# A change to a kernel

A Trainium2 kernel in Tile for eight cores. Each change is traced through the code before it is run; then its result is given, and at the end why.

## The inputs

From the reference program:

~~~python
kernel_name = 'mk_seq_postln_d1_jaxref_r8_59decb'
_drawn_inputs = setup_float32
def setup_float32(seed: int=0):
    np.random.seed(seed)
    _w = jnp.asarray
    def _L0_attn_setup():
        import jax, jax.numpy as jnp
        import numpy as np
        B, T, D = (2, 256, 512)
        H, KVH = (32, 8)
        HD = D // H
        key = jax.random.key(0)
        ks = jax.random.split(key, 5)
        s = 0.02
        return {'x': jax.random.normal(ks[0], (B, T, D), dtype=jnp.float32), 'Wq': jax.random.normal(ks[1], (D, D), dtype=jnp.float32) * s, 'bq': jnp.zeros((D,), dtype=jnp.float32), 'Wk': jax.random.normal(ks[2], (D, KVH * HD), dtype=jnp.float32) * s, 'bk': jnp.zeros((KVH * HD,), dtype=jnp.float32), 'Wv': jax.random.normal(ks[3], (D, KVH * HD), dtype=jnp.float32) * s, 'bv': jnp.zeros((KVH * HD,), dtype=jnp.float32), 'Wo': jax.random.normal(ks[4], (D, D), dtype=jnp.float32) * s, 'bo': jnp.zeros((D,), dtype=jnp.float32)}
    _L0_attn_in = _L0_attn_setup()
    def _L0_ffn_setup():
        import jax, jax.numpy as jnp
        import numpy as np
        HIDDEN = 512
        INTER = 1376
        def _ternary_quantize(w):
            scale = jnp.mean(jnp.abs(w))
            return jnp.clip(jnp.round(w / scale), -1.0, 1.0) * scale
        key = jax.random.key(0)
        kx, kg, ku, kd = jax.random.split(key, 4)
        x = jax.random.normal(kx, (2, 256, HIDDEN), dtype=jnp.float32)
        w_gate = _ternary_quantize(jax.random.normal(kg, (INTER, HIDDEN), dtype=jnp.float32) * 0.02)
        w_up = _ternary_quantize(jax.random.normal(ku, (INTER, HIDDEN), dtype=jnp.float32) * 0.02)
        w_down = _ternary_quantize(jax.random.normal(kd, (HIDDEN, INTER), dtype=jnp.float32) * 0.02)
        return {'x': x, 'w_gate': w_gate, 'w_up': w_up, 'w_down': w_down}
    _L0_ffn_in = _L0_ffn_setup()
    _d = {'L0_attn_x': _L0_attn_in['x'], 'L0_attn_Wq': _L0_attn_in['Wq'], 'L0_attn_bq': _L0_attn_in['bq'], 'L0_attn_Wk': _L0_attn_in['Wk'], 'L0_attn_bk': _L0_attn_in['bk'], 'L0_attn_Wv': _L0_attn_in['Wv'], 'L0_attn_bv': _L0_attn_in['bv'], 'L0_attn_Wo': _L0_attn_in['Wo'], 'L0_attn_bo': _L0_attn_in['bo'], 'L0_ffn_w_gate': _L0_ffn_in['w_gate'], 'L0_ffn_w_up': _L0_ffn_in['w_up'], 'L0_ffn_w_down': _L0_ffn_in['w_down']}
    _x0 = _d['L0_attn_x']
    _d['L0_attn_x'] = jax.random.normal(jax.random.fold_in(jax.random.key(0), 1), (4, 256, 512), dtype=_x0.dtype)
    del _x0
    return _d
def setup_float32(seed=0):
    import zlib
    import numpy as np
    out = dict(_drawn_inputs(seed))
    spreads = {'L0_attn_bq': (0.0, 0.8),
     'L0_attn_bk': (0.0, 0.8),
     'L0_attn_bv': (0.0, 0.1),
     'L0_attn_bo': (0.0, 0.1)}
    factors = {'L0_attn_Wq': 8.0, 'L0_attn_Wk': 8.0}
    for name, (base, spread) in spreads.items():
        noise = np.random.default_rng([zlib.crc32(name.encode()), seed]).standard_normal(out[name].shape)
        drawn = base * np.exp(spread * noise) if base else spread * noise
        out[name] = jnp.asarray(drawn.astype(out[name].dtype))
    for name, factor in factors.items():
        out[name] = (out[name] * factor).astype(out[name].dtype)
    return out
def setup_inputs():
    return {k: jnp.asarray(v).astype(jnp.bfloat16) for k, v in setup_float32(0).items()}
~~~

## The kernel

This version passes the check below. Lines that stand in the diff are not repeated here, as marked.

~~~python
from concourse import mybir
import concourse.bass as bass
A = mybir.ActivationFunctionType
ALU = mybir.AluOpType
AX = mybir.AxisListType
BF = mybir.dt.bfloat16
F32 = mybir.dt.float32
I16 = mybir.dt.int16
NEG = -1.0e30
EPS = 1e-5
C = 0.5 - 2.0 ** -16
ALL = ("core_a", "core_b", "hbm")
def input_shard_spec():
    return {
        "L0_attn_x": (("core_a", "core_b"), None, None),
        "L0_ffn_w_gate": (ALL, None),
# ... lines 17 to 29 stand in the diff
        def psb(name, dt=F32, shape=(128, 512)):
            return ps.tile(list(shape), dt, name=name, tag="b", bufs=3)
# ... lines 32 to 116 stand in the diff
        every = sb.tile([128, 8, 512], BF, name="every")
# ... lines 118 to 318 stand in the diff
                          in_=every[:].rearrange("p (b s) d -> p b s d", s=2))
~~~

## The check

Each version is built for the chip and then run in the instruction-level simulator with its race detector on. The run must end, and the outputs must be finite and agree with the reference within bounds. A version can fail by a data race, a semaphore race, a deadlock, NaN or inf, wrong values, a read of memory that it has not written, or a refusal by the build. The simulator fills memory that was never written with NaN and refuses most reads of bytes that still belong to an earlier tile. Tile gives a tile its slot at its first write; tiles of one tag take their slots in the order in which the code first writes them, while other ready work may be reordered; a deadlock over slots is found when the kernel is built.

## Change 1, to the kernel above

~~~diff
--- before.py
+++ after.py
@@ -17,13 +17,19 @@
         "L0_ffn_w_up": (ALL, None),
         "L0_ffn_w_down": (ALL, None),
     }
+class InOrder:
+    def __init__(self, tc, eng):
+        self.tc, self.eng = tc, eng
+    def __getattr__(self, name):
+        fn = getattr(self.eng, name)
+        def call(*args, **kw):
+            return self.tc.keep_in_program_order(fn(*args, **kw))
+        return call
 def kernel(tc, ins, outs):
     nc = tc.nc
     x = ins["L0_attn_x"]
     out = outs[0]
-    pid_sp = nc.sync.partition_id()
-    pid_pe = nc.tensor.partition_id()
-    pid_pl = nc.gpsimd.partition_id()
+    sp, pe, act, dve, pool = (InOrder(tc, e) for e in (nc.sync, nc.tensor, nc.scalar, nc.vector, nc.gpsimd))
     with tc.sbuf_pool(name="sb", bufs=1) as sb, tc.psum_pool(name="ps", bufs=1) as ps:
         def psa(name, dt=F32, shape=(128, 512)):
             return ps.tile(list(shape), dt, name=name, tag="a", bufs=3)
@@ -32,85 +38,86 @@
         def psc(name, dt=F32, shape=(128, 512)):
             return ps.tile(list(shape), dt, name=name, tag="c", bufs=2)
         xt = sb.tile([128, 2, 512], BF, name="xt")
-        nc.sync.dma_start(out=xt[:], in_=x[0].rearrange("(t p) d -> p t d", p=128))
+        sp.dma_start(out=xt[:], in_=x[0].rearrange("(t p) d -> p t d", p=128))
         wk = sb.tile([128, 4, 128], BF, name="wk")
-        nc.scalar.dma_start(out=wk[:], in_=ins["L0_attn_Wk"].rearrange("(k p) c -> p k c", p=128))
-        wq = sb.tile([128, 4, 512], BF, name="wq")
-        nc.sync.dma_start(out=wq[:], in_=ins["L0_attn_Wq"].rearrange("(k p) c -> p k c", p=128))
+        act.dma_start(out=wk[:], in_=ins["L0_attn_Wk"].rearrange("(p k) c -> p k c", k=4))
+        wq = sb.tile([128, 2, 2, 512], BF, name="wq")
+        wqv = ins["L0_attn_Wq"].rearrange("(p h k) c -> h p k c", h=2, k=2)
+        sp.dma_start(out=wq[:, 0], in_=wqv[0])
+        sp.dma_start(out=wq[:, 1], in_=wqv[1])
+        wv = sb.tile([128, 4, 128], BF, name="wv")
+        act.dma_start(out=wv[:], in_=ins["L0_attn_Wv"].rearrange("(p k) c -> p k c", k=4))
         brow = sb.tile([1, 1280], BF, name="brow")
-        nc.scalar.dma_start(out=brow[:, 0:512], in_=ins["L0_attn_bq"].rearrange("(o c) -> o c", o=1))
-        nc.scalar.dma_start(out=brow[:, 512:640], in_=ins["L0_attn_bk"].rearrange("(o c) -> o c", o=1))
-        nc.scalar.dma_start(out=brow[:, 640:768], in_=ins["L0_attn_bv"].rearrange("(o c) -> o c", o=1))
-        nc.scalar.dma_start(out=brow[:, 768:1280], in_=ins["L0_attn_bo"].rearrange("(o c) -> o c", o=1))
-        wv = sb.tile([128, 4, 128], BF, name="wv")
-        nc.sync.dma_start(out=wv[:], in_=ins["L0_attn_Wv"].rearrange("(k p) c -> p k c", p=128))
+        def bias(name, lo, n):
+            sp.dma_start(out=brow[:, lo:lo + n], in_=ins[name].rearrange("(o c) -> o c", o=1))
+        bias("L0_attn_bk", 512, 128)
+        bias("L0_attn_bq", 0, 512)
         wgn = sb.tile([128, 2, 512], BF, name="wgn")
         wun = sb.tile([128, 2, 512], BF, name="wun")
         for wn, key in ((wgn, "L0_ffn_w_gate"), (wun, "L0_ffn_w_up")):
-            nc.sync.dma_start(out=wn[:, 0, :], in_=ins[key][0:128, :])
-            nc.sync.dma_start(out=wn[0:44, 1, :], in_=ins[key][128:172, :])
+            sp.dma_start(out=wn[:, 0, :], in_=ins[key][0:128, :])
+            sp.dma_start(out=wn[0:44, 1, :], in_=ins[key][128:172, :])
+        bias("L0_attn_bv", 640, 128)
         wdn = sb.tile([64, 1376], BF, name="wdn")
-        nc.sync.dma_start(out=wdn[:], in_=ins["L0_ffn_w_down"][:, :])
+        sp.dma_start(out=wdn[:], in_=ins["L0_ffn_w_down"][:, :])
         wo = sb.tile([128, 4, 512], BF, name="wo")
         for j in range(4):
-            nc.sync.dma_start(
-                out=wo[:, j, :],
-                in_=ins["L0_attn_Wo"].rearrange("(g j d) c -> j g d c", g=8, j=4)[j],
-            )
+            sp.dma_start(out=wo[:, j, :], in_=ins["L0_attn_Wo"].rearrange("(g j d) c -> j g d c", g=8, j=4)[j])
+        bias("L0_attn_bo", 768, 512)
+        pid_sp = nc.sync.partition_id()
         xq = sb.tile([128, 512], BF, name="xq")
-        nc.sync.dma_start(out=xq[:], in_=x[0].rearrange("(i s) d -> i s d", s=2)[:, bass.ds(pid_sp % 2, 1), :])
+        sp.dma_start(out=xq[:], in_=x[0].rearrange("(i s) d -> i s d", s=2)[:, bass.ds(pid_sp % 2, 1), :])
+        pid_pe = nc.tensor.partition_id()
+        ppe = nc.tensor.snap(pid_pe % 2)
+        pid_pl = nc.gpsimd.partition_id()
+        zz = sb.tile([128, 128], BF, name="zz")
+        dve.memset(zz[:], 0.0)
+        ones = sb.tile([1, 256], BF, name="ones")
+        dve.memset(ones[:], 1.0)
+        warm = sb.tile([128, 1], F32, name="warm")
+        act.activation(out=warm[:], in_=zz[:, 0:1], func=A.Exp)
         ident = sb.tile([128, 128], BF, name="ident")
-        nc.gpsimd.memset(ident[:], 0.0)
-        nc.gpsimd.affine_select(out=ident[:], in_=ident[:], compare_op=ALU.not_equal, fill=1.0,
-                                base=0, pattern=[[-1, 128]], channel_multiplier=1)
-        i32r = sb.tile([32, 4, 32], BF, name="i32r")
-        nc.gpsimd.memset(i32r[:], 0.0)
-        nc.gpsimd.affine_select(out=i32r[:], in_=i32r[:], compare_op=ALU.not_equal, fill=1.0,
-                                base=0, pattern=[[0, 4], [-1, 32]], channel_multiplier=1)
-        strips = sb.tile([32, 2, 192], BF, name="strips")
-        nc.gpsimd.memset(strips[:], 0.0)
-        for p in range(2):
-            nc.gpsimd.affine_select(out=strips[:, p, :], in_=strips[:, p, :], compare_op=ALU.is_ge, fill=NEG,
-                                    base=64 + p, pattern=[[-1, 192]], channel_multiplier=2)
-        strip = sb.tile([32, 1, 192], BF, name="strip")
-        nc.gpsimd.tensor_copy(out=strip[:], in_=strips[:, bass.ds(pid_pl % 2, 1), :])
+        pool.affine_select(out=ident[:], in_=zz[:], compare_op=ALU.not_equal, fill=1.0,
+                           base=0, pattern=[[-1, 128]], channel_multiplier=1)
+        strips = sb.tile([64, 2, 128], BF, name="strips")
+        for s in range(2):
+            pool.affine_select(out=strips[:, s, :], in_=zz[0:64], compare_op=ALU.is_ge, fill=NEG,
+                               base=s, pattern=[[-1, 128]], channel_multiplier=2)
+        strip = sb.tile([64, 1, 128], BF, name="strip")
+        pool.tensor_copy(out=strip[:], in_=strips[:, bass.ds(pid_pl % 2, 1), :])
         sel = sb.tile([32, 2, 128], BF, name="sel")
-        nc.gpsimd.memset(sel[:], -1.0)
-        nc.gpsimd.affine_select(out=sel[:], in_=sel[:], compare_op=ALU.is_ge, fill=0.0,
-                                base=0, pattern=[[-4, 2], [0, 128]], channel_multiplier=1)
-        nc.gpsimd.affine_select(out=sel[:], in_=sel[:], compare_op=ALU.is_ge, fill=0.0,
-                                base=3, pattern=[[4, 2], [0, 128]], channel_multiplier=-1)
+        for s in range(2):
+            pool.affine_select(out=sel[:, s, :], in_=zz[0:32], compare_op=ALU.not_equal, fill=-1.0,
+                               base=-s, pattern=[[0, 128]], channel_multiplier=1)
+        ipat = sb.tile([64, 4, 4, 32], BF, name="ipat")
+        for b in range(2):
+            pool.affine_select(out=ipat[:, b], in_=zz[0:64].rearrange("p (j r) -> p j r", j=4),
+                               compare_op=ALU.not_equal, fill=1.0,
+                               base=-32 * b, pattern=[[0, 4], [-1, 32]], channel_multiplier=1)
         mske = sb.tile([128, 2], F32, name="mske")
-        nc.vector.memset(mske[:, 0:1], 0.0)
-        nc.vector.memset(mske[:, 1:2], 0.25)
+        dve.memset(mske[:, 0:1], 0.0)
+        dve.memset(mske[:, 1:2], 0.25)
         for T in range(4):
-            nc.vector.memset(mske[32 * T:32 * T + 16, 0:1], 0.25)
-            nc.vector.memset(mske[32 * T:32 * T + 16, 1:2], 0.0)
-        ones = sb.tile([1, 256], BF, name="ones")
-        nc.vector.memset(ones[:], 1.0)
-        negc = sb.tile([128, 1], F32, name="negc")
-        nc.vector.memset(negc[:], -C)
+            dve.memset(mske[32 * T:32 * T + 16, 0:1], 0.25)
+            dve.memset(mske[32 * T:32 * T + 16, 1:2], 0.0)
         mhalf = sb.tile([128, 1], F32, name="mhalf")
-        nc.vector.memset(mhalf[:], -0.5)
+        dve.memset(mhalf[:], -0.5)
         ST = sb.tile([128, 4, 2, 2, 128], BF, name="ST")
-        MV = sb.tile([128, 4, 6, 128], BF, name="MV")
-        MP = sb.tile([128, 4, 4, 8], BF, name="MP")
-        nc.vector.memset(MP[:], 0.0)
-        nc.gpsimd.memset(MV[32:64], 0.0)
-        nc.gpsimd.memset(MV[64:128], 0.0)
-        i32b = i32r[:].rearrange("p j r -> p (j r)").unsqueeze(1).broadcast_to([32, 4, 128])
-        for base, lo in ((32, 0), (64, 1)):
-            nc.vector.tensor_copy(out=MV[base:base + 32, :, lo, :], in_=i32b)
-            nc.vector.tensor_copy(out=MV[base:base + 32, :, lo + 4, :], in_=i32b)
-        a0 = strip[:, 0:1, 64:192].broadcast_to([32, 16, 128])
-        a1 = strip[:, 0:1, 0:128].broadcast_to([32, 16, 128])
-        nc.vector.tensor_copy(out=ST[32:64].rearrange("p a b c k -> p (a b c) k"), in_=a0)
-        nc.vector.tensor_copy(out=ST[64:96].rearrange("p a b c k -> p (a b c) k"), in_=a1)
+        MV = sb.tile([128, 4, 4, 128], BF, name="MV")
+        MP = sb.tile([128, 4, 4, 2], BF, name="MP")
+        dve.tensor_copy(out=MV[32:64].rearrange("p t b q -> p (t b) q"),
+                        in_=zz[0:32].unsqueeze(1).broadcast_to([32, 16, 128]))
+        dve.tensor_copy(out=ipat[:, 2:4], in_=ipat[:, 0:2])
+        for T in range(4):
+            dve.tensor_copy(out=MV[64:128, T].rearrange("p b q -> p (b q)"),
+                            in_=ipat[:].rearrange("p b j r -> p (b j r)"))
         for T in range(4):
             for t in range(2):
-                nc.vector.tensor_copy(out=ST[96:128, T, :, t, :], in_=sel[:])
+                dve.tensor_copy(out=ST[32:64, T, :, t, :], in_=sel[:])
+        dve.tensor_copy(out=ST[64:128].rearrange("p a b c k -> p (a b c) k"),
+                        in_=strip[:].broadcast_to([64, 16, 128]))
         vaug = sb.tile([128, 2, 8, 17], BF, name="vaug")
-        nc.vector.memset(vaug[:, :, :, 16:17], 1.0)
+        dve.memset(vaug[:, :, :, 16:17], 1.0)
         gT = sb.tile([128, 4, 8, 172], BF, name="gT")
         uT = sb.tile([128, 4, 8, 172], BF, name="uT")
         dT = sb.tile([128, 8, 11, 64], BF, name="dT")
@@ -118,201 +125,258 @@
         mg = sb.tile([128, 4, 172], BF, name="mg")
         mu = sb.tile([128, 4, 172], BF, name="mu")
         md = sb.tile([128, 11, 64], BF, name="md")
-        nc.vector.memset(md[96:128, 10, :], 0.0)
+        dve.memset(md[96:128, 10, :], 0.0)
+        def dummy(tile, n):
+            for _ in range(n):
+                pe.matmul(tile[:], lhsT=zz[:], rhs=zz[:].unsqueeze(1).broadcast_to([128, 4, 128]), start=True, stop=True)
         with tc.collective(replica_groups=[list(range(8))], sems=4,
                            shared_outs=[gT[:], uT[:], dT[:], every[:]]) as cc:
-            pxt = psc("pxt", BF, (128, 4, 2, 128))
+            wm = psb("wm")
+            dummy(wm, 6)
+            pxa = psc("pxa", BF, (128, 2, 2, 128))
+            pxb = psc("pxb", BF, (128, 2, 2, 128))
+            for k in range(4):
+                for t in range(2):
+                    pe.transpose((pxa if k < 2 else pxb)[:, k % 2, t, :],
+                                 xt[:, t, :].rearrange("p (c k) -> p k c", k=4)[:, k, :], ident[:])
+            xT = sb.tile([128, 4, 256], BF, name="xT")
+            dve.tensor_copy(out=xT[:, 0:2], in_=pxa[:].rearrange("p k t c -> p k (t c)"))
+            act.copy(out=xT[:, 2:4], in_=pxb[:].rearrange("p k t c -> p k (t c)"))
+            pk = psa("pk", F32, (128, 256))
+            for k in range(4):
+                pe.matmul(pk[:], lhsT=wk[:, k, :], rhs=xT[:, k, :], start=(k == 0), stop=False)
+            pe.matmul(pk[:], lhsT=brow[:, 512:640], rhs=ones[:, 0:256], start=False, stop=True)
+            wqr = sb.tile([128, 4, 4, 8, 16], BF, name="wqr")
+            def reorder(eng, k):
+                eng.tensor_copy(out=wqr[:, k], in_=wq[:, k // 2, k % 2, :].rearrange("p (g j d) -> p j g d", g=8, j=4))
+            reorder(dve, 0)
+            reorder(dve, 1)
+            keo = sb.tile([128, 2, 256], BF, name="keo")
+            dve.tensor_scalar(out=keo[:, 0], in0=pk[:], scalar1=mske[:, 0:1], scalar2=None, op0=ALU.mult)
+            act.activation(out=keo[:, 1], in_=pk[:], func=A.Copy, scale=mske[:, 1:2])
+            bqr = sb.tile([1, 4, 8, 16], BF, name="bqr")
+            reorder(pool, 3)
+            reorder(dve, 2)
+            dve.tensor_copy(out=bqr[:], in_=brow[:, 0:512].rearrange("p (g j d) -> p j g d", g=8, j=4))
+            def st_k(eng, T):
+                eng.tensor_copy(out=ST[0:32, T].rearrange("p a t k -> p a (t k)"), in_=keo[32 * T:32 * T + 32])
+            st_k(dve, 0)
+            st_k(pool, 2)
+            st_k(pool, 3)
+            pqs = [psa("pq", F32, (128, 2, 128)) for _ in range(2)]
+            for k in range(4):
+                for j in range(4):
+                    pe.matmul(pqs[j // 2][:, j % 2, :], lhsT=wqr[:, k, j].rearrange("p g d -> p (g d)"),
+                              rhs=xT[:, k, bass.ds(ppe, 128, step=2)], start=(k == 0 and j % 2 == 0), stop=False)
+            for j in range(4):
+                pe.matmul(pqs[j // 2][:, j % 2, :], lhsT=bqr[:, j].rearrange("p g d -> p (g d)"), rhs=ones[:, 0:128],
+                          start=False, stop=True)
+            qsb = sb.tile([128, 4, 4, 32], BF, name="qsb")
+            qo = qsb[:].rearrange("p b j r -> p j b r")
+            dve.tensor_copy(out=qo[:, 0:2], in_=pqs[0][:].rearrange("p j (b r) -> p j b r", b=4))
+            act.copy(out=qo[:, 2:4], in_=pqs[1][:].rearrange("p j (b r) -> p j b r", b=4))
+            def mv_q(eng, T):
+                eng.tensor_copy(out=MV[0:32, T], in_=qsb[32 * T:32 * T + 32].rearrange("p b j r -> p b (j r)"))
+            mv_q(dve, 0)
+            st_k(dve, 1)
+            mv_q(dve, 1)
+            mv_q(pool, 2)
+            mv_q(pool, 3)
+            pv = psb("pv", F32, (128, 2, 128))
             for t in range(2):
                 for k in range(4):
-                    nc.tensor.transpose(pxt[:, k, t, :], xt[:, t, 128 * k:128 * k + 128], ident[:])
-            xT = sb.tile([128, 4, 256], BF, name="xT")
-            nc.vector.tensor_copy(out=xT[:, 0:2], in_=pxt[:, 0:2].rearrange("p k t c -> p k (t c)"))
-            nc.scalar.copy(out=xT[:, 2:4], in_=pxt[:, 2:4].rearrange("p k t c -> p k (t c)"))
-            pk = psa("pk", F32, (128, 256))
-            nc.tensor.matmul(pk[:], lhsT=brow[:, 512:640], rhs=ones[:, 0:256], start=True, stop=False)
-            for k in range(4):
-                nc.tensor.matmul(pk[:], lhsT=wk[:, k, :], rhs=xT[:, k, :], start=False, stop=(k == 3))
-            keo = sb.tile([128, 2, 256], BF, name="keo")
-            nc.vector.tensor_scalar(out=keo[:, 0], in0=pk[:], scalar1=mske[:, 0:1], scalar2=None, op0=ALU.mult)
-            nc.scalar.activation(out=keo[:, 1], in_=pk[:], func=A.Copy, scale=mske[:, 1:2])
-            for T in range(4):
-                nc.vector.tensor_copy(out=ST[0:32, T].rearrange("p a t k -> p a (t k)"), in_=keo[32 * T:32 * T + 32])
-            wqr = sb.tile([128, 4, 4, 8, 16], BF, name="wqr")
-            for k in range(4):
-                eng = nc.vector if k % 2 == 0 else nc.gpsimd
-                eng.tensor_copy(out=wqr[:, k], in_=wq[:, k, :].rearrange("p (g j d) -> p j g d", g=8, j=4))
-            bqr = sb.tile([1, 4, 8, 16], BF, name="bqr")
-            nc.vector.tensor_copy(out=bqr[:], in_=brow[:, 0:512].rearrange("p (g j d) -> p j g d", g=8, j=4))
-            pq = psa("pq", F32, (128, 4, 128))
-            ppe = nc.tensor.snap(pid_pe % 2)
-            for j in range(4):
-                nc.tensor.matmul(pq[:, j, :], lhsT=bqr[:, j].rearrange("p g d -> p (g d)"), rhs=ones[:, 0:128],
-                                 start=True, stop=False)
+                    pe.matmul(pv[:, t, :], lhsT=xT[:, k, 128 * t:128 * t + 128], rhs=wv[:, k, :],
+                              start=(k == 0), stop=False)
+                pe.matmul(pv[:, t, :], lhsT=ones[:, 0:128], rhs=brow[:, 640:768], start=False, stop=True)
+            act.copy(out=vaug[:, :, :, 0:16], in_=pv[:].rearrange("p t (g d) -> p t g d", g=8))
+            incs = []
+            def ffn_shard(wn, mine, dst, sem, tile):
                 for k in range(4):
-                    nc.tensor.matmul(pq[:, j, :], lhsT=wqr[:, k, j].rearrange("p g d -> p (g d)"),
-                                     rhs=xT[:, k, bass.ds(ppe, 128, step=2)], start=False, stop=(k == 3))
-            qsb = sb.tile([128, 4, 4, 32], BF, name="qsb")
-            qo = qsb[:].rearrange("p b j r -> p j b r")
-            qi = pq[:].rearrange("p j (b r) -> p j b r", b=4)
-            nc.vector.tensor_copy(out=qo[:, 0:2], in_=qi[:, 0:2])
-            nc.scalar.copy(out=qo[:, 2:4], in_=qi[:, 2:4])
-            for T in range(4):
-                src = qsb[32 * T:32 * T + 32].rearrange("p b j r -> p b (j r)")
-                nc.vector.tensor_copy(out=MV[0:32, T, 0:4, :], in_=src)
-                nc.vector.tensor_copy(out=MV[0:32, T, 4:6, :], in_=src[:, 2:4])
-            pv = psa("pv", F32, (128, 2, 128))
-            for t in range(2):
-                nc.tensor.matmul(pv[:, t, :], lhsT=ones[:, 0:128], rhs=brow[:, 640:768], start=True, stop=False)
-                for k in range(4):
-                    nc.tensor.matmul(pv[:, t, :], lhsT=xT[:, k, 128 * t:128 * t + 128], rhs=wv[:, k, :],
-                                     start=False, stop=(k == 3))
-            nc.scalar.copy(out=vaug[:, :, :, 0:16], in_=pv[:].rearrange("p t (g d) -> p t g d", g=8))
-            incs = []
-            for wn, mine, dst, sem in ((wgn, mg, gT, 0), (wun, mu, uT, 1)):
-                pw = psc("pw", BF, (128, 4, 172))
-                for k in range(4):
-                    nc.tensor.transpose(pw[:, k, 0:128], wn[:, 0, 128 * k:128 * k + 128], ident[:])
-                    nc.tensor.transpose(pw[:, k, 128:172], wn[0:44, 1, 128 * k:128 * k + 128], ident[0:44, 0:44])
-                (nc.vector.tensor_copy if sem == 0 else nc.scalar.copy)(out=mine[:], in_=pw[:])
+                    pe.transpose(tile[:, k, 0:128], wn[:, 0, 128 * k:128 * k + 128], ident[:])
+                    pe.transpose(tile[:, k, 128:172], wn[0:44, 1, 128 * k:128 * k + 128], ident[0:44, 0:44])
+                act.copy(out=mine[:], in_=tile[:])
                 incs.append(cc.remote_dma_broadcast_einops(dst[:], mine[:], remote_sem=cc.sems[sem],
                                                            repeat="R p k f -> S p k R f"))
-            pwd = psc("pwd", BF, (128, 11, 64))
-            for a in range(11):
-                n = 128 if a < 10 else 96
-                nc.tensor.transpose(pwd[0:n, a, :], wdn[:, 128 * a:128 * a + n], ident[0:64, 0:64])
-            nc.vector.tensor_copy(out=md[:, 0:10, :], in_=pwd[:, 0:10, :])
-            nc.vector.tensor_copy(out=md[0:96, 10, :], in_=pwd[0:96, 10, :])
-            incs.append(cc.remote_dma_broadcast_einops(dT[:].rearrange("p r a h -> p r (a h)"),
-                                                       md[:].rearrange("p a h -> p (a h)"),
-                                                       remote_sem=cc.sems[2], repeat="R p f -> S p R f"))
+            def down_shard():
+                pwd = psb("pwd", BF, (128, 11, 64))
+                for a in range(11):
+                    n = 128 if a < 10 else 96
+                    pe.transpose(pwd[0:n, a, :], wdn[:, 128 * a:128 * a + n], ident[0:64, 0:64])
+                act.copy(out=md[:, 0:10, :], in_=pwd[:, 0:10, :])
+                act.copy(out=md[0:96, 10, :], in_=pwd[0:96, 10, :])
+                incs.append(cc.remote_dma_broadcast_einops(dT[:].rearrange("p r a h -> p r (a h)"),
+                                                           md[:].rearrange("p a h -> p (a h)"),
+                                                           remote_sem=cc.sems[2], repeat="R p f -> S p R f"))
             on = sb.tile([128, 4, 8, 16], BF, name="on")
-            for T in range(4):
+            live = {}
+            def scores(T):
                 s01 = psa("s01")
                 for b, lo, w in ((0, 0, 64), (1, 128, 128)):
-                    nc.tensor.matmul(s01[:, lo:lo + 2 * w], lhsT=MV[:, T, b, :], rhs=ST[:, T, :, 0, 0:w],
-                                     start=True, stop=True)
+                    pe.matmul(s01[:, lo:lo + 2 * w], lhsT=MV[:, T, b, :], rhs=ST[:, T, :, 0, 0:w],
+                              start=True, stop=True)
                 s2 = psa("s2")
                 s2v = s2[:, 0:384].rearrange("p (a k) -> p a k", a=2)
-                nc.tensor.matmul(s2v[:, :, 0:128], lhsT=MV[:, T, 2, :], rhs=ST[:, T, :, 0, :], start=True, stop=True)
-                nc.tensor.matmul(s2v[:, :, 128:192], lhsT=MV[:, T, 4, :], rhs=ST[:, T, :, 1, 0:64], start=True, stop=True)
+                pe.matmul(s2v[:, :, 0:128], lhsT=MV[0:64, T, 2, :], rhs=ST[0:64, T, :, 0, :], start=True, stop=True)
+                pe.matmul(s2v[:, :, 128:192], lhsT=MV[:, T, 2, :], rhs=ST[:, T, :, 1, 0:64], start=True, stop=True)
                 s3 = psa("s3")
                 s3v = s3[:].rearrange("p (a k) -> p a k", a=2)
-                nc.tensor.matmul(s3v[:, :, 0:128], lhsT=MV[:, T, 3, :], rhs=ST[:, T, :, 0, :], start=True, stop=True)
-                nc.tensor.matmul(s3v[:, :, 128:256], lhsT=MV[:, T, 5, :], rhs=ST[:, T, :, 1, :], start=True, stop=True)
+                pe.matmul(s3v[:, :, 0:128], lhsT=MV[0:64, T, 3, :], rhs=ST[0:64, T, :, 0, :], start=True, stop=True)
+                pe.matmul(s3v[:, :, 128:256], lhsT=MV[:, T, 3, :], rhs=ST[:, T, :, 1, :], start=True, stop=True)
                 srcs = [s01[:, 0:128].rearrange("p (a k) -> p a k", a=2),
                         s01[:, 128:384].rearrange("p (a k) -> p a k", a=2), s2v, s3v]
+                for b in range(4):
+                    dve.tensor_reduce(out=MP[:, T, b, :], in_=srcs[b], axis=AX.X, op=ALU.max)
+            def maxrows(T):
                 pm = psc("pm", BF, (128, 4, 128))
                 for b in range(4):
-                    nc.vector.tensor_reduce(out=MP[:, T, b, :].rearrange("p (a c) -> p a c", a=2)[:, :, b],
-                                            in_=srcs[b], axis=AX.X, op=ALU.max)
-                    nc.tensor.transpose(pm[96:104, b, :], MP[:, T, b, :], ident[:])
-                nc.vector.tensor_copy(out=MV[96:104, T, 0:4, :], in_=pm[96:104, 0:4, :])
-                nc.scalar.copy(out=MV[96:104, T, 4:6, :], in_=pm[96:104, 2:4, :])
+                    pe.transpose(pm[32:34, b, :], MP[:, T, b, :], ident[:])
+                act.copy(out=MV[32:34, T], in_=pm[32:34])
+            def probs(T):
                 pts = []
                 for par in range(2):
-                    st = psb("st")
-                    nc.tensor.matmul(st[:], lhsT=ST[:, T, par, 0, :], rhs=MV[:, T, 0:4, :], start=True, stop=True)
+                    st = psb("st", F32, (128, 4, 128))
+                    pe.matmul(st[:, 0:2], lhsT=ST[:, T, par, 0, :], rhs=MV[:, T, 0:2, :], start=True, stop=True)
+                    pe.matmul(st[:, 2:4], lhsT=ST[0:64, T, par, 0, :], rhs=MV[0:64, T, 2:4, :], start=True, stop=True)
                     pt = sb.tile([128, 4, 128], BF, name="pt", bufs=4)
-                    nc.scalar.activation(out=pt[:].rearrange("p b q -> p (b q)"), in_=st[:], func=A.Exp)
+                    act.activation(out=pt[:], in_=st[:], func=A.Exp)
                     pts.append(pt)
                 st1 = psb("st1", F32, (128, 2, 2, 128))
                 for par in range(2):
-                    nc.tensor.matmul(st1[:, par], lhsT=ST[:, T, par, 1, :], rhs=MV[:, T, 4:6, :], start=True, stop=True)
+                    pe.matmul(st1[:, par], lhsT=ST[:, T, par, 1, :], rhs=MV[:, T, 2:4, :], start=True, stop=True)
                 pt1 = sb.tile([128, 2, 2, 128], BF, name="pt1", bufs=2)
-                nc.scalar.activation(out=pt1[:], in_=st1[:], func=A.Exp)
+                act.activation(out=pt1[:], in_=st1[:], func=A.Exp)
+                live[T] = pts, pt1
+            def values(T):
+                pts, pt1 = live[T]
                 o = psc("o", F32, (128, 4, 2, 17))
                 for par in range(2):
                     g = 2 * T + par
                     for b in range(4):
-                        nc.tensor.matmul(o[:, b, par, :], lhsT=pts[par][:, b, :], rhs=vaug[:, 0, g, :],
-                                         start=True, stop=(b < 2))
+                        pe.matmul(o[:, b, par, :], lhsT=pts[par][:, b, :], rhs=vaug[:, 0, g, :],
+                                  start=True, stop=(b < 2))
                         if b >= 2:
-                            nc.tensor.matmul(o[:, b, par, :], lhsT=pt1[:, par, b - 2, :], rhs=vaug[:, 1, g, :],
-                                             start=False, stop=True)
+                            pe.matmul(o[:, b, par, :], lhsT=pt1[:, par, b - 2, :], rhs=vaug[:, 1, g, :],
+                                      start=False, stop=True)
                 rec = sb.tile([128, 4, 2, 1], F32, name="rec", bufs=2)
-                nc.vector.reciprocal(out=rec[:], in_=o[:, :, :, 16:17])
-                nc.vector.tensor_tensor(out=on[:, :, 2 * T:2 * T + 2, :], in0=o[:, :, :, 0:16],
-                                        in1=rec[:].broadcast_to([128, 4, 2, 16]), op=ALU.mult)
-            pot = psc("pot", BF, (128, 4, 4, 32))
-            for b in range(4):
-                nc.tensor.transpose(pot[:, b].rearrange("p j r -> p (j r)"),
-                                    on[:, b].rearrange("p g d -> p (g d)"), ident[:])
+                dve.reciprocal(out=rec[:], in_=o[:, :, :, 16:17])
+                dve.tensor_tensor(out=on[:, :, 2 * T:2 * T + 2, :], in0=o[:, :, :, 0:16],
+                                  in1=rec[:].broadcast_to([128, 4, 2, 16]), op=ALU.mult)
+            scores(0)
+            ffn_shard(wgn, mg, gT, 0, psb("pwg", BF, (128, 4, 172)))
+            ffn_shard(wun, mu, uT, 1, psb("pwu", BF, (128, 4, 172)))
+            maxrows(0)
+            scores(1)
+            down_shard()
+            probs(0)
+            for T in range(1, 4):
+                maxrows(T)
+                if T < 3:
+                    scores(T + 1)
+                probs(T)
+                values(T - 1)
+            pys = [psa("py", F32, (128, 256)) for _ in range(2)]
+            for h in range(2):
+                cs = slice(256 * h, 256 * h + 256)
+                pe.matmul(pys[h][:], lhsT=ones[:, 0:128], rhs=brow[:, 768 + 256 * h:1024 + 256 * h], start=True, stop=False)
+                pe.matmul(pys[h][:], lhsT=ident[:], rhs=xq[:, cs], start=False, stop=False)
+            values(3)
+            act.activation(out=warm[:], in_=zz[:, 0:1], func=A.Silu)
             oT = sb.tile([128, 4, 4, 32], BF, name="oT")
-            ov = pot[:].rearrange("p b j r -> p j b r")
-            nc.vector.tensor_copy(out=oT[:, 0:2], in_=ov[:, 0:2])
-            nc.scalar.copy(out=oT[:, 2:4], in_=ov[:, 2:4])
-            py = psa("py")
-            nc.tensor.matmul(py[:], lhsT=ones[:, 0:128], rhs=brow[:, 768:1280], start=True, stop=False)
-            nc.tensor.matmul(py[:], lhsT=ident[:], rhs=xq[:], start=False, stop=False)
-            for j in range(4):
-                nc.tensor.matmul(py[:], lhsT=oT[:, j].rearrange("p b r -> p (b r)"), rhs=wo[:, j, :],
-                                 start=False, stop=(j == 3))
-            def layernorm(src, dst, nm):
-                stt = sb.tile([128, 6], F32, name=nm + "s")
-                nc.vector.bn_stats(out=stt[:], in_=src)
+            for hb in range(2):
+                pot = psc("pot", BF, (128, 2, 4, 32))
+                for b in (2 * hb, 2 * hb + 1):
+                    pe.transpose(pot[:, b % 2].rearrange("p j r -> p (j r)"),
+                                 on[:, b].rearrange("p g d -> p (g d)"), ident[:])
+                (dve.tensor_copy if hb == 0 else act.copy)(out=oT[:, :, 2 * hb:2 * hb + 2, :],
+                                                           in_=pot[:].rearrange("p b j r -> p j b r"))
+            for h in range(2):
+                for j in range(4):
+                    pe.matmul(pys[h][:], lhsT=oT[:, j].rearrange("p b r -> p (b r)"),
+                              rhs=wo[:, j, 256 * h:256 * h + 256], start=False, stop=(j == 3))
+            wm2 = psa("wm2")
+            dummy(wm2, 6)
+            def layernorm(srcs, dst, nm):
+                stt = sb.tile([128, 2, 6], F32, name=nm + "s")
+                for h in range(2):
+                    dve.bn_stats(out=stt[:, h, :], in_=srcs[h])
                 mv = sb.tile([128, 2], F32, name=nm + "m")
-                nc.vector.bn_aggr(out=mv[:], in_=stt[:])
+                dve.bn_aggr(out=mv[:], in_=stt[:])
                 ve = sb.tile([128, 1], F32, name=nm + "v")
-                nc.vector.tensor_scalar(out=ve[:], in0=mv[:, 1:2], scalar1=EPS, scalar2=None, op0=ALU.add)
+                dve.tensor_scalar(out=ve[:], in0=mv[:, 1:2], scalar1=EPS, scalar2=None, op0=ALU.add)
                 rs = sb.tile([128, 1], F32, name=nm + "r")
-                nc.gpsimd.tensor_tensor(out=rs[:], in0=ve[:], in1=mhalf[:], op=ALU.pow)
-                nc.vector.tensor_scalar(out=dst, in0=src, scalar1=mv[:, 0:1], scalar2=rs[:],
-                                        op0=ALU.subtract, op1=ALU.mult)
+                pool.tensor_tensor(out=rs[:], in0=ve[:], in1=mhalf[:], op=ALU.pow)
+                cen = [sb.tile([128, 256], F32, name=nm + "c") for _ in range(2)]
+                for h in (1, 0):
+                    dve.tensor_scalar(out=cen[h][:], in0=srcs[h], scalar1=mv[:, 0:1], scalar2=None, op0=ALU.subtract)
+                act.activation(out=dst[:, 256:512], in_=cen[1][:], func=A.Copy, scale=rs[:])
+                dve.tensor_scalar(out=dst[:, 0:256], in0=cen[0][:], scalar1=rs[:], scalar2=None, op0=ALU.mult)
             x1 = sb.tile([128, 512], BF, name="x1")
-            layernorm(py[:], x1[:], "l1")
-            px1 = psc("px1", BF, (128, 4, 128))
-            for k in range(4):
-                nc.tensor.transpose(px1[:, k, :], x1[:, 128 * k:128 * k + 128], ident[:])
+            layernorm([pys[0][:], pys[1][:]], x1, "l1")
             x1T = sb.tile([128, 4, 128], BF, name="x1T")
-            nc.vector.tensor_copy(out=x1T[:], in_=px1[:])
+            for h in range(2):
+                px1 = psc("px1", BF, (128, 2, 128))
+                for k in range(2):
+                    pe.transpose(px1[:, k, :], x1[:, 256 * h + 128 * k:256 * h + 128 * k + 128], ident[:])
+                (dve.tensor_copy if h == 0 else act.copy)(out=x1T[:, 2 * h:2 * h + 2], in_=px1[:])
             for s, dst in ((0, gT), (1, uT), (2, dT)):
                 cc.wait_inc(cc.sems[s], incs[s], acquire=[dst[:]])
             gv = gT[:].rearrange("p k r f -> p k (r f)")
             uv = uT[:].rearrange("p k r f -> p k (r f)")
             iq = sb.tile([128, 11, 128], BF, name="iq")
-            pd = psa("pd")
-            for g0 in range(0, 11, 4):
-                tiles = list(range(g0, min(g0 + 4, 11)))
-                n = len(tiles)
-                pg = psb("pg", F32, (128, 4, 128))
-                pu = psb("pu", F32, (128, 4, 128))
+            pds = []
+            groups = [(0, 4), (4, 4), (8, 2), (10, 1)]
+            def gate_up(gi):
+                g0, n = groups[gi]
+                get = psb if gi % 2 == 0 else psa
+                pg = get("pg", F32, (128, n, 128))
+                pu = get("pu", F32, (128, n, 128))
+                m = 128 if g0 < 10 else 96
                 for pw, wv_ in ((pg, gv), (pu, uv)):
-                    for q, a in enumerate(tiles):
+                    for q in range(n):
+                        a = g0 + q
+                        for k in range(4):
+                            pe.matmul(pw[0:m, q, :], lhsT=wv_[:, k, 128 * a:128 * a + m], rhs=x1T[:, k, :],
+                                      start=(k == 0), stop=(k == 3))
+                sg = sb.tile([128, n, 128], F32, name="sg", tag="sg", bufs=2)
+                act.activation(out=sg[0:m], in_=pg[0:m], func=A.Silu, scale=1.0 / 128.0)
+                v = sb.tile([128, n, 128], F32, name="v", tag="v", bufs=2)
+                dve.tensor_tensor(out=v[0:m], in0=sg[0:m], in1=pu[0:m], op=ALU.mult)
+                s = sb.tile([128, n, 128], F32, name="s", tag="s", bufs=2)
+                act.activation(out=s[0:m], in_=v[0:m], func=A.Sign)
+                w = sb.tile([128, n, 128], I16, name="w", tag="w", bufs=2)
+                dve.scalar_tensor_tensor(out=w[0:m], in0=s[0:m], scalar=-C, in1=v[0:m], op0=ALU.mult, op1=ALU.add)
+                wc = sb.tile([128, n, 128], I16, name="wc", tag="wc", bufs=2)
+                dve.tensor_scalar(out=wc[0:m], in0=w[0:m], scalar1=127.0, scalar2=-128.0, op0=ALU.min, op1=ALU.max)
+                dve.tensor_scalar(out=iq[0:m, g0:g0 + n], in0=wc[0:m], scalar1=128.0, scalar2=None, op0=ALU.mult)
+            def down(gi, halves):
+                g0, n = groups[gi]
+                for h in halves:
+                    for a in range(g0, g0 + n):
                         m = 128 if a < 10 else 96
-                        for k in range(4):
-                            nc.tensor.matmul(pw[0:m, q, :], lhsT=wv_[:, k, 128 * a:128 * a + m], rhs=x1T[:, k, :],
-                                             start=(k == 0), stop=(k == 3))
-                pieces = [(128, 0, n)] if tiles[-1] < 10 else [(128, 0, n - 1), (96, n - 1, n)]
-                for m, lo, hi in pieces:
-                    sg = sb.tile([128, 4, 128], F32, name="sg", bufs=2)
-                    nc.scalar.activation(out=sg[0:m, lo:hi], in_=pg[0:m, lo:hi], func=A.Silu, scale=1.0 / 128.0)
-                    v = sb.tile([128, 4, 128], F32, name="v", bufs=2)
-                    nc.vector.tensor_tensor(out=v[0:m, lo:hi], in0=sg[0:m, lo:hi], in1=pu[0:m, lo:hi], op=ALU.mult)
-                    vp = sb.tile([128, 4, 128], I16, name="vp", bufs=2)
-                    vn = sb.tile([128, 4, 128], I16, name="vn", bufs=2)
-                    nc.scalar.activation(out=vp[0:m, lo:hi], in_=v[0:m, lo:hi], func=A.Relu, bias=negc[0:m])
-                    nc.scalar.activation(out=vn[0:m, lo:hi], in_=v[0:m, lo:hi], func=A.Relu, scale=-1.0, bias=negc[0:m])
-                    bp = sb.tile([128, 4, 128], BF, name="bp", bufs=2)
-                    bn = sb.tile([128, 4, 128], BF, name="bn", bufs=2)
-                    nc.vector.tensor_scalar(out=bp[0:m, lo:hi], in0=vp[0:m, lo:hi], scalar1=127.0, scalar2=128.0,
-                                            op0=ALU.min, op1=ALU.mult)
-                    nc.vector.tensor_scalar(out=bn[0:m, lo:hi], in0=vn[0:m, lo:hi], scalar1=128.0, scalar2=128.0,
-                                            op0=ALU.min, op1=ALU.mult)
-                    nc.vector.tensor_tensor(out=iq[0:m, g0 + lo:g0 + hi], in0=bp[0:m, lo:hi], in1=bn[0:m, lo:hi],
-                                            op=ALU.subtract)
-                for a in tiles:
-                    m = 128 if a < 10 else 96
-                    nc.tensor.matmul(pd[:], lhsT=iq[0:m, a, :], rhs=dT[0:m, :, a, :], start=(a == 0), stop=(a == 10))
-            dp = sb.tile([128, 512], I16, name="dp")
-            nc.scalar.activation(out=dp[:], in_=pd[:], func=A.Relu, bias=negc[:])
-            dn = sb.tile([128, 512], I16, name="dn")
-            nc.vector.tensor_scalar(out=dn[:], in0=pd[:], scalar1=C, scalar2=0.0, op0=ALU.add, op1=ALU.min)
-            y1 = sb.tile([128, 512], F32, name="y1")
-            nc.vector.scalar_tensor_tensor(out=y1[:], in0=dn[:], scalar=-128.0, in1=x1[:], op0=ALU.max, op1=ALU.add)
-            y2 = sb.tile([128, 512], F32, name="y2")
-            nc.vector.scalar_tensor_tensor(out=y2[:], in0=dp[:], scalar=127.0, in1=y1[:], op0=ALU.min, op1=ALU.add)
+                        pe.matmul(pds[h][:], lhsT=iq[0:m, a, :], rhs=dT[0:m, 4 * h:4 * h + 4, a, :],
+                                  start=(a == 0), stop=(a == 10))
+            gate_up(0)
+            gate_up(1)
+            pds.extend(psc("pd", F32, (128, 256)) for _ in range(2))
+            down(0, (0, 1))
+            gate_up(2)
+            gate_up(3)
+            down(1, (0, 1))
+            down(2, (0, 1))
+            down(3, (0, 1))
+            y2s = []
+            for h in range(2):
+                ds_ = sb.tile([128, 256], F32, name="ds")
+                act.activation(out=ds_[:], in_=pds[h][:], func=A.Sign)
+                dw = sb.tile([128, 256], I16, name="dw")
+                dve.scalar_tensor_tensor(out=dw[:], in0=ds_[:], scalar=-C, in1=pds[h][:], op0=ALU.mult, op1=ALU.add)
+                dc = sb.tile([128, 256], BF, name="dc")
+                dve.tensor_scalar(out=dc[:], in0=dw[:], scalar1=127.0, scalar2=-128.0, op0=ALU.min, op1=ALU.max)
+                y2 = sb.tile([128, 256], F32, name="y2")
+                dve.tensor_tensor(out=y2[:], in0=dc[:], in1=x1[:, 256 * h:256 * h + 256], op=ALU.add)
+                y2s.append(y2[:])
             mine = sb.tile([128, 512], BF, name="mine")
-            layernorm(y2[:], mine[:], "l2")
+            layernorm(y2s, mine, "l2")
             inc = cc.remote_dma_broadcast_einops(every[:], mine[:], remote_sem=cc.sems[3], repeat="R p f -> S p R f")
             cc.wait_inc(cc.sems[3], inc, acquire=[every[:]])
         nc.sync.dma_start(out=out.rearrange("b (i s) d -> i b s d", s=2),
~~~

### Trace

1. Hunks in order.
   - `InOrder` sends most engine calls through `keep_in_program_order`.
   - Loads: weights move to a `(p k)` row split, `wq` becomes two halves, and the bias loads move to `sp`.
   - Constants: `ident`, `strips`, `sel` and `ipat` are selected from `zz`. `MV` shrinks to 4 blocks, `MP` to 2 columns, and `ST` rows 32..127 are relaid.
   - Projections: `pxa`/`pxb` are on tag c, `pk` and two `pq` on a, `wm` and `pv` on b.
   - Attention is pipelined over T with `scores`, `maxrows`, `probs` and `values`.
   - `layernorm` takes two halves and makes two `cen` tiles.
   - The FFN runs groups of 4, 4, 2 and 1. The tail loops over h with `ds_`, `dw`, `dc` and `y2`.

2. Row split. Is the contraction still matched? `xt[...].rearrange("p (c k) -> p k c", k=4)[:, k, :]` puts feature 4c+k on partition c. `wk` and `wv` with `(p k)` hold row 4p+k. `wq` with `(p h k)` holds 4p+2h+k, read as `wq[:, k // 2, k % 2, :]`. All agree.

3. Mask blocks. `ipat[:, b]` gets 1 where p = 32b+r for b = 0, 1, and blocks 2 and 3 copy those. `MV[64:128, T]` therefore picks strip row 32(b%2)+r. `strips` keeps 0 where 2p+s-k >= 0, so the query at 2p+s sees keys up to itself. Blocks 2 and 3 use the full 128 rows against key tile 1 and only rows 0:64 against key tile 0, which needs no mask. The arithmetic holds.

4. Max rows. `sel` is -1 where p = s, so `ST` row 32+s subtracts on parity s only. `MV[32:64]` is zeroed, then `MV[32:34]` receives the two maxima from `pm[32:34]`. Before that write, `scores` multiplies the -1 rows by zeros. `ST[0:32]` is written by `st_k` for T = 0, 1 (DVE) and T = 2, 3 (Pool), and `MV[0:32]` likewise by `mv_q`. No 32-row band is left unwritten.

5. PSUM bits. `pqs` uses `start=(k == 0 and j % 2 == 0)`. The Trainium skill's PSUM page says the first matmul clears the bits of the whole bank and later ones overwrite where the bit is clear. So j = 1 at k = 0 overwrites and then accumulates, and j = 2, 3 do the same in the second bank. `pv` finishes t = 0 before t = 1 starts. The two `pds` are separate tiles, so their interleaved groups do not clear each other.

6. PSUM slots (a 3, b 3, c 2: 8 banks). Does program order block one?
   - Tag a: `pk`, `pq`, `pq`, then `s01`, `s2`, `s3`. They are freed by the keo reads, the two qo copies and the reduces, all earlier in each queue. `py`, `py`, `wm2` follow T = 3, and gate group 1 follows the `cen` reads.
   - Tag b: `wm`, `pv`, `pwg`; `pwu` and `pwd` follow `wm` and the vaug copy; the three `st` tiles of T = 0 follow the ACT copies of `pwg`, `pwu` and `pwd`, those of each later T follow earlier exponentials.
   - Tag c: `pm` and `o` alternate. At T = 2, `maxrows` comes after `values(0)`, whose readers do not need `pm(2)`. The two `pot`, two `px1` and two `pds` are each preceded by reads of the former pair.

   The largest tile is 4*128*4 = 2048 bytes, one bank. No cycle here.

7. Score buffers in SBUF. `pt` has 4 slots and two tiles per T. T = 2 needs the T = 0 pair, whose reads in `values(0)` precede `probs(2)` on the PE queue. `pt1` with 2 slots closes in the same place.

8. `cen`: do two tiles of one name in a pool with `bufs=1` block? By Tile's default tag they share one slot. `cen[1]` is written first. `cen[0]` then waits for the ACT read of `cen[1]`, which needs `rs` from Pool, which needs `ve`, earlier on DVE. ACT can proceed, so the slot comes back and the DVE goes on. This costs overlap but closes no cycle.

9. `y2`: the same question. `y2 = sb.tile([128, 256], F32, name="y2")` runs for h = 0 and h = 1 with neither `tag` nor `bufs`, in `tc.sbuf_pool(name="sb", bufs=1)`. Variable and name are both `y2`, so one tag holds one slot. The other per-trip tiles that must overlap ask for more, such as `name="pt", bufs=4`.
   - Trip h = 0: the `tensor_tensor` writes `y2`(0), which takes the slot. `y2s.append(y2[:])` keeps it for later.
   - Trip h = 1: `ds_`, `dw` and `dc` reuse their slots, as their h = 0 readers are done. The write of `y2`(1) needs the slot of `y2`(0).
   - The readers of `y2`(0) are `dve.bn_stats(out=stt[:, 0, :], in_=srcs[0])` and the `cen[0]` subtraction, both after the loop in `layernorm(y2s, mine, "l2")`.

10. Can those readers run first? On the kept DVE order they stand behind the write of `y2`(1). Free reordering would not help either: the `cen[0]` subtraction needs `mv`, `bn_aggr` needs both halves of `stt`, and `bn_stats` for h = 1 reads `y2`(1). The cycle is `y2`(1) write, release of `y2`(0), `cen[0]`, `mv`, `bn_stats` of `y2`(1), `y2`(1) write. The first layernorm avoids it because its sources are `py` tiles on tag a with three slots.

11. Remaining places. `iq` rows 96..127 of block 10 are not read, since m = 96 in both `gate_up` and `down`. Pool operands are all SBUF, including `rs` and the `wqr` copies. The collective waits still precede the `gv`, `uv` and `dT` reads.

12. Weighing. Layout, masks and PSUM reuse trace clean. The single `y2` slot holding two tiles live together is certain on every schedule and is found while slots are assigned, before any value exists. The remaining doubt is whether two calls with one explicit name really share a tag; no printed line of the earlier kernel tests it with `bufs=1`. The forecast is a slot deadlock at build.

Verdict before the run: it deadlocks (chance of passing: 27 in 100).

### Result

The version deadlocked.

~~~text
concourse.bass_interp.DeadlockException: Deadlock detected!
Tile y2_769 (needed by I-770, InstTensorTensor from kernel.py::26) is waiting for a slot of tag 'y2' (without tag= or offset=, a tile's tag is its name) of pool 'sb' (bufs=1); all of that tag's slots are held by y2_761.
If the tiles on a line above must be live at the same time, raise bufs= for their tag or give some of them another tag.
Core 0, ins I-773, InstBNStats from kernel.py::26 deadlocked waiting for instruction I-770, InstTensorTensor from kernel.py::26 to start in instruction I-773
Core 0, ins I-774, InstBNStats from kernel.py::26 deadlocked waiting for instruction I-770, InstTensorTensor from kernel.py::26 to complete in instruction I-774
Core 0, ins I-783, InstTensorScalarPtr from kernel.py::26 deadlo
~~~

## Trying a fix

Step 9 already found this fault and step 10 its cycle: tile y2_761 is the h = 0 half and holds the only slot of tag 'y2', and the I-770 write of y2_769 waits for it. BNStats I-773 and I-774 wait on I-770; the I-783 line is cut. Two slots are needed.

~~~diff
--- before.py
+++ after.py
@@ -373,5 +373,5 @@
                 dc = sb.tile([128, 256], BF, name="dc")
                 dve.tensor_scalar(out=dc[:], in0=dw[:], scalar1=127.0, scalar2=-128.0, op0=ALU.min, op1=ALU.max)
-                y2 = sb.tile([128, 256], F32, name="y2")
+                y2 = sb.tile([128, 256], F32, name="y2", bufs=2)
                 dve.tensor_tensor(out=y2[:], in0=dc[:], in1=x1[:, 256 * h:256 * h + 256], op=ALU.add)
                 y2s.append(y2[:])
~~~

Each half of y2 now gets its own slot, so the second write waits for no later reader and both bn_stats can run. The extra slot takes 1024 bytes per partition, small beside the printed tiles. The cen pair still shares one slot, but the ACT read that frees it needs only rs, which does not depend on cen[0]. The remaining risk is a race or wrong value in the rewritten attention or FFN, which the deadlock hid; the layouts recount correctly. Chance of passing: 88 in 100.

The patched version stopped with an error in the simulator.

~~~text
concourse.bass_interp.WorkerFailure: Worker process crashed during simulation: 1 (exit code 1), 2 (exit code 1), 4 (exit code 1), 5 (exit code 1), 6 (exit code 1), 7 (exit code 1), 8 (exit code 1)
Worker 1 raised RuntimeError: I-270: start=False matmul into pq_251 outside an open accumulation group in that PSUM bank (none started, already stopped, or the data belongs to another group): missing start=True?
(The other workers' errors are in this exception's `raised`, and on stderr.)
~~~

### A second try, on top of the first

The slot deadlock is gone; a fault that it hid now shows. The simulator rejects I-270, a start=False matmul into pq_251. In the interleaved loop, `start=(k == 0 and j % 2 == 0)` opens the group on the even j only, so the odd j enters the bank with start=False on columns that no start named. In the bias loop the even j also sets stop=True before the odd j writes with start=False. The message does not say which of the two I-270 is. Step 5 argued from the chip's bits, while the check wants an open group. A repair must give each j its own start and stop, and a second start within an unfinished group would clear bits. So each j runs its four k and its bias before the next, as `pv` does per t.

~~~diff
--- before.py
+++ after.py
@@ -165,9 +165,8 @@
             st_k(pool, 3)
             pqs = [psa("pq", F32, (128, 2, 128)) for _ in range(2)]
-            for k in range(4):
-                for j in range(4):
+            for j in range(4):
+                for k in range(4):
                     pe.matmul(pqs[j // 2][:, j % 2, :], lhsT=wqr[:, k, j].rearrange("p g d -> p (g d)"),
-                              rhs=xT[:, k, bass.ds(ppe, 128, step=2)], start=(k == 0 and j % 2 == 0), stop=False)
-            for j in range(4):
+                              rhs=xT[:, k, bass.ds(ppe, 128, step=2)], start=(k == 0), stop=False)
                 pe.matmul(pqs[j // 2][:, j % 2, :], lhsT=bqr[:, j].rearrange("p g d -> p (g d)"), rhs=ones[:, 0:128],
                           start=False, stop=True)
~~~

Every j now opens, accumulates and closes its group before its bank neighbour starts, and a start clears bits but keeps finished data. The same 20 matmuls run, and the wqr and bqr writes need nothing from pq, so no new cycle forms. The groups of pv, o, py and pd recount as opened and closed properly. The simulator stopped at I-270, so the attention with 64-row operands, the max rows and the FFN tail are still unrun, and one of them could fail. Chance of passing: 80 in 100.

The patched version passed the check.

The run confirms both patches together, in the simulator and not on a chip. The first patch cures the deadlock. The second only quiets the check: it puts the same 20 matmuls in another order, and by step 5 the old order gives the same sums on a chip up to rounding. The second try's "A repair must give each j its own start and stop" is stronger than the message, which asks only that a start=False matmul fall inside an open group of its bank. It gives up the k-outer order: j = 0 now needs all four `wqr` blocks before j = 1 starts. The first forecast's "needs only rs" is false: that ACT read also needs `cen[1]`. The `cen` pair still shares a slot; `bufs=2` would free it.

## Why change 1 failed

The rule that decides the deadlock comes from the message: without `tag=` or `offset=`, a tile's tag is its name, so a name used on two trips in a pool with `bufs=1`, with no `bufs=` of its own, has one slot. The earlier kernel was protected by its single full-width `y2`, which held nothing across trips.

The second fault has its own rule, also from a message: in this kernel the simulator takes a start=False matmul only inside an open accumulation group of that PSUM bank. The message names no loop, but the numbers point to one. In the first message tiles and instructions share one count, from y2_761 to I-774. If pq_251 is the first of the two tiles and nothing else takes a number, the 16 matmuls of the k loop are I-253 to I-268, and I-270 is the bias matmul of j = 1. It comes just after the bias matmul of j = 0 set stop=True in the same bank. The likely fault is therefore the early stop, and not the odd j at k = 0, which the simulator let pass on this count. The earlier kernel gave every j of `pq` its own start=True and stop, one j after another. By the rule of the Trainium skill's PSUM page that step 5 uses, the odd j would overwrite and then accumulate, and `last_mm` has no observable effect, so the sums themselves would be right. It is the check that needs the group to be open still.

On a chip. The build stops while the instructions are being ordered, so no program exists and nothing reaches a chip.

The trace in hindsight. The forecast of a slot deadlock was right, and steps 9 and 10 decided it. The result settles the doubt of step 12, whether two calls with one explicit name share a tag: they do. Step 8 had closed `cen` as slow but not circular, and the passing run, where the pair still shares a slot, agrees.

Step 5 holds for the chip's bits, but it did not ask whether the check accepts a start=False matmul after its bank neighbour's stop=True, or on columns that no start covered. Step 12's "Layout, masks and PSUM reuse trace clean" therefore missed the `pqs` groups, a fault that the deadlock hid until the first try.

To carry over. When a change splits one buffer into halves made in a loop and kept in a list, compare the number of halves live together with the `bufs` of their tag, which is the tile's name when no `tag=` or `offset=` is given. When it interleaves matmuls in one PSUM bank, check also that every start=False matmul falls inside a group that is still open there, with no neighbour's stop=True before it, and that no start=True comes while another group of that bank and those quadrants is unfinished. Giving each column range its own start and stop, one after another, is a safe way to do so.
